# A change to a kernel

A Trainium2 kernel in raw Bass. Each change is traced through the code before it is run; then its result is given, and at the end why.

## The inputs

From the reference program:

~~~python
kernel_name = 'mk_audio_tower_d1_tok_audfeat512_r4_4d97aa'
~~~

The reference program's inputs, by name, type and shape:

~~~text
x: float32 [16, 750, 7]
L0_tok_W: float32 [128, 4680]
L0_tok_b: float32 [128]
L0_attn_W: float32 [128, 128]
L0_ffn_router_w: float32 [16, 128]
L0_ffn_router_b: float32 [16]
L0_ffn_w1: float32 [16, 512, 128]
L0_ffn_b1: float32 [16, 512]
L0_ffn_w2: float32 [16, 128, 512]
L0_ffn_b2: float32 [16, 128]
~~~

## The kernel

This version passes the check below. Parts that the changes do not touch are left out, as marked.

~~~python
from contextlib import ExitStack
import concourse.bass as bass
from concourse import mybir
F32 = mybir.dt.float32
F32R = mybir.dt.float32r
BF16 = mybir.dt.bfloat16
U32 = mybir.dt.uint32
ALU = mybir.AluOpType
ACT = mybir.ActivationFunctionType
AX = mybir.AxisListType
P = 128
B = 16
STEPS = 749
T = 6
LAST = STEPS - (T - 1) * P
C = 8
D = 128
E = 16
FF = 512
# ... lines 20 to 25 stand in the diff
def after(eng, sem, value):
    if not isinstance(value, int) or value > 0:
        eng.wait_ge(sem, value)
class Link:
    def __init__(self, eng, sem, base, per):
        self.eng, self.sem, self.base, self.per, self.n = eng, sem, base, per, 0
    def __call__(self, instruction):
        self.n += 1
        instruction.then_inc(self.sem, 1)
        self.eng.wait_ge(self.sem, self.base + self.n)
    def end(self):
        assert self.n == self.per, (self.n, self.per)
def build(nc, xa, xb, x0, w4, w3x, w3y, tok_b, attn_w, router_w, router_b, w1, b1, w2, b2, out):
    ctx = ExitStack()
    with ctx:
        def sb(name, shape, dt=F32):
            return ctx.enter_context(nc.sbuf_tensor(name, shape, dt))
        def sem(name):
            return ctx.enter_context(nc.semaphore(name))
        BT = B * T
        ident = sb("ident", [P, P])
        ones = sb("ones", [P, P])
        before = sb("before", [P, P + 1])
# ... lines 49 to 57 stand in the diff
        bias0 = sb("bias0", [P, D])
        iota16 = sb("iota16", [P, T, E])
        iotai = sb("iotai", [P, T, E], mybir.dt.int32)
# ... lines 61 to 77 left out
        inc3 = sb("inc3", [P, 2, 512])
        loc3 = sb("loc3", [P, 2, 512])
# ... lines 80 to 84 left out
        rundy = sb("rundy", [P, 2, D])
        hb = sb("hb", [P, T, D])
        h1 = sb("h1", [P, T, D])
        x1 = sb("x1", [P, T, D])
        x1T = sb("x1T", [P, T * P])
        kT = sb("kT", [P, T * P])
# ... lines 91 to 94 left out
        probs = sb("probs", [P, T * P])
        probsT = sb("probsT", [P, T * P])
        st1 = sb("st1", [P, T, 6])
        st2 = sb("st2", [P, T, 6])
        nw = sb("nw", [P, 8, T])
        x2 = sb("x2", [P, T, D])
        x2T = sb("x2T", [P, T * P])
# ... lines 102 to 124 stand in the diff
        w_hi = sem("w_hi")
        consts = sem("consts")
        pchain = sem("pool_chain")
        paths = sem("paths")
        inc2_ready, run2_ready, s2_sum = sem("inc2_ready"), sem("run2_ready"), sem("s2_sum")
        a2_ready = sem("a2_ready")
        inc3_ready, loc3_ready = sem("inc3_ready"), sem("loc3_ready")
        a3_sum, a3_hi, a3_lo = sem("a3_sum"), sem("a3_hi"), sem("a3_lo")
        pack_sum, pack_copied = sem("pack_sum"), sem("pack_copied")
        main_done, weighted = sem("main_done"), sem("weighted")
        rundy_ready, path_sum, h_ready = sem("rundy_ready"), sem("path_sum"), sem("h_ready")
        ch_pre, ch_w, ch_run2, ch_setup = sem("ch_pre"), sem("ch_w"), sem("ch_run2"), sem("ch_setup")
        h_saved, x1_ready, x1T_psum, x1T_ready = sem("h_saved"), sem("x1_ready"), sem("x1T_psum"), sem("x1T_ready")
        k_psum, k_ready, k_ready2 = sem("k_psum"), sem("k_ready"), sem("k_ready2")
        scores, negmax_ready, exp_ready = sem("scores"), sem("negmax_ready"), sem("exp_ready")
        pT_psum, pT_ready, pv_psum, attended = sem("pT_psum"), sem("pT_ready"), sem("pv_psum"), sem("attended")
        ch_ln1, ch_ln2, ch_att = sem("ch_ln1"), sem("ch_ln2"), sem("ch_att")
# ... lines 142 to 160 stand in the diff
            sp.dma_start(xbs[:], xb).then_inc(ld, 16)
            sp.dma_start(x0s[:], x0.broadcast_to([P, B * C])).then_inc(ld, 16)
# ... lines 163 to 168 stand in the diff
            for k, src in enumerate(srcs):
# ... lines 170 to 200 stand in the diff
            link = Link(pool, pchain, 0, N_PC)
            g.memset(ones[:], 1.0).then_inc(consts, 1)
            link(g.memset(bias0[:], 0.0))
            g.memset(v_all[:, B * T * C:], 0.0).then_inc(consts, 1)
            g.memset(a1_all[:, B * T * C:], 0.0).then_inc(consts, 1)
            g.memset(b1_all[:, B * T * C:], 0.0).then_inc(consts, 1)
            g.memset(d1_all[:, B * T * C:], 0.0).then_inc(consts, 1)
            g.memset(carry[:, 0, :], 0.0).then_inc(consts, 1)
            g.memset(run2[:, 0, :], 0.0).then_inc(consts, 1)
            link(g.memset(pack[:, :, 192:256], 0.0))
            g.memset(pack[:, :, 208:209], 1.0).then_inc(consts, 1)
            g.memset(pack[:, :, 232:233], 1.0).then_inc(consts, 1)
            link(g.memset(ident[:], 0.0))
            g.affine_select(out=ident[:], in_=ident[:], compare_op=ALU.not_equal, fill=1.0, base=0,
                            pattern=[[-1, P]], channel_multiplier=1).then_inc(consts, 1)
            link(g.memset(before[:], 1.0))
            g.affine_select(out=before[:], in_=before[:], compare_op=ALU.is_gt, fill=0.0, base=0,
                            pattern=[[1, P + 1]], channel_multiplier=-1).then_inc(consts, 1)
            link(g.memset(upto[:], 1.0))
            g.affine_select(out=upto[:], in_=upto[:], compare_op=ALU.is_ge, fill=0.0, base=0,
                            pattern=[[1, P]], channel_multiplier=-1).then_inc(consts, 1)
# ... lines 222 to 232 stand in the diff
                pool.wait_ge(inc2_ready, b + 1)
                after(pool, s2_sum, b)
                link = Link(pool, ch_run2, b * (T - 2), T - 2)
# ... lines 236 to 241 left out
            def loc3_of(b, i, v):
                pool.wait_ge(a2_ready, b + 1)
                after(pool, a3_sum, 2 * T * b + 2 * i - 2)
                g.tensor_tensor(loc3[:, i % 2, :].rearrange("p (a c) -> p a c", c=C),
                                c2[:, i, :].unsqueeze(2).broadcast_to([P, 64, C]),
                                v[:, i, :].unsqueeze(1).broadcast_to([P, 64, C]),
                                ALU.mult).then_inc(loc3_ready, 1)
            def rundy_of(b, i):
# ... lines 250 to 253 left out
                prev = bias0[:] if i == 0 else rundy[:, i % 2, :]
                g.tensor_tensor(rundy[:, (i + 1) % 2, :], prev, dy[:, i % 2, :], ALU.add)\
                    .then_inc(rundy_ready, 1)
            def save_h(a):
                pool.wait_ge(h_ready, T * a + T)
# ... lines 259 to 270 stand in the diff
                            loc3_of(b, i + 2, v_cur)
                        if i == 2:
                            run2_of(b + 1)
# ... lines 274 to 286 stand in the diff
            for k in range(6):
                act.wait_ge(ldw[k % 2], 16 * (k // 2 + 1))
                a_.activation(w4h[:, k, :], wstage[:, k % 2, :], ACT.Copy).then_inc(w_hi, 1)
            act.wait_ge(consts, N_CONST)
# ... lines 291 to 304 left out
            def packT_of(b, i):
                act.wait_ge(pack_sum, T * b + i + 1)
                a_.activation(packT[:, i % 2, :], psS[:, 0:256], ACT.Copy).then_inc(pack_copied, 1)
            def h_of(b, i):
# ... lines 309 to 312 left out
                a_.activation(hb[:, i, :], psS[:, 0:P], ACT.Copy).then_inc(h_ready, 1)
            def x1T_copy(a):
                act.wait_ge(x1T_psum, a + 1)
                a_.activation(x1T[:], psW[:, 0:T * P], ACT.Copy).then_inc(x1T_ready, 1)
            def k_copy(a):
                act.wait_ge(k_psum, a + 1)
                a_.activation(kT[:], psW[:, 0:T * P], ACT.Copy)
                a_.activation(kk[:, 4:6, :], psW[:, T * P:(T + 2) * P], ACT.Copy).then_inc(k_ready, 1)
# ... lines 321 to 327 left out
            def pT_copy(a, gi):
                n = max(PLACE[q] + (q + 1) * P for q in GROUPS[gi])
                act.wait_ge(pT_psum, 4 * a + gi + 1)
# ... lines 331 to 338 stand in the diff
            def body(b, tok, att, fin):
                a, f = b - 1, b - 2
                if att:
                    h_of(a, T - 1)
                for i in range(T):
                    if tok and i + 1 < T:
                        hi_of(b, i + 1)
                        packT_of(b, i + 1)
                    if tok and i >= 1:
                        h_of(b, i - 1)
                    if i == 0 and fin:
                        x2T_copy(f)
                    if i == 1 and fin:
                        router_exp(f)
                    if att:
                        if i == 0:
                            x1T_copy(a)
                        if i == 1:
                            k_copy(a)
                            exp_of(a, 0)
                        if i >= 2:
                            pT_copy(a, i - 2)
                            if i - 1 < 4:
                                exp_of(a, i - 1)
                if tok:
                    hi_of(b + 1, 0)
                    packT_of(b + 1, 0)
# ... lines 366 to 368 left out
            body(1, True, True, False)
            with act.Fori(2, B) as b:
                body(b, True, True, True)
# ... lines 372 to 391 stand in the diff
                                 xas[:].rearrange("p (b t c) -> p b t c", t=T, c=C), x0b, ALU.subtract))
            dve.wait_ge(paths, 1)
            d.scalar_tensor_tensor(a1_all[:, 0:n0], v_all[:, 0:n0], 0.5, xas[:], ALU.mult, ALU.add).then_inc(paths, 1)
            link(d.tensor_scalar(xbs[:], xas[:], 0.5, None, ALU.mult))
            d.scalar_tensor_tensor(b1_all[:, 0:n0], v_all[:, 0:n0], 1.0 / 6, xbs[:], ALU.mult, ALU.add).then_inc(paths, 1)
            link(d.tensor_scalar(xas[:], xas[:], 1.0 / 6, None, ALU.mult))
            d.scalar_tensor_tensor(d1_all[:, 0:n0], v_all[:, 0:n0], 1.0 / 24, xas[:], ALU.mult, ALU.add).then_inc(paths, 1)
# ... lines 399 to 404 stand in the diff
                d.tensor_tensor(w4l[:, k, :], wstage[:, k % 2, :], w4h[:, k, :].bitcast(F32),
                                ALU.subtract).then_inc(w_split, 1)
            dve.wait_ge(w_split, 6)
            d.tensor_copy(w4l[64:96, 5, :], w4h[64:96, 5, :].bitcast(F32)).then_inc(w_split, 1)
# ... lines 409 to 523 left out
            def attend(a, gi):
# ... lines 525 to 534 left out
                d.tensor_tensor(h1[:, qs[0]:qs[-1] + 1, :], h1[:, qs[0]:qs[-1] + 1, :],
                                x1[:, qs[0]:qs[-1] + 1, :], ALU.add).then_inc(attended, 1)
                link.end()
            def ln2(a):
                dve.wait_ge(attended, 4 * a + 4)
                link = Link(dve, ch_ln2, a * N_LN, N_LN)
                norm(link, st2, h1, x2).then_inc(x2_ready, 1)
# ... lines 542 to 551 left out
            def gates_of(f, link):
                def wide(x):
                    return x.unsqueeze(2).broadcast_to([P, T, E])
# ... lines 555 to 558 left out
                left = pr[:]
                for n in range(2):
                    link(d.tensor_reduce(r6[:, 3 + n, :], left, AX.X, ALU.max))
# ... lines 562 to 576 stand in the diff
                    after(dve, loc3_ready, T * b + 2)
                    after(dve, weighted, 2 * T * b)
                    d.tensor_copy(v_cur[:], v_nxt[:]).then_inc(v_cur_ready, 1)
                    dve.wait_ge(v_cur_ready, b + 1)
                link = None
                for i in range(T):
                    if tok:
                        if i + 1 < T:
                            lo_of(b, i + 1)
                        if i + 2 < T:
                            inc3_of(b, i + 2, v_cur)
                        if i == 2:
                            inc2_of(b + 1)
                        if i == T - 1:
                            a2_of(b + 1)
                            inc3_of(b + 1, 0, v_nxt)
                            inc3_of(b + 1, 1, v_nxt)
                        weigh(b, i, 0)
                    if att and i == 0:
# ... lines 596 to 601 stand in the diff
                        link = router_logits(f)
                    if fin and i == 1:
                        gates_of(f, link)
                    if att and i >= 1:
                        if i >= 2:
                            attend(a, i - 2)
                        if i - 1 < 4:
                            negmax_of(a, i - 1)
                if att:
                    ln2(a)
                if tok:
                    lo_of(b + 1, 0)
# ... lines 614 to 618 left out
            body(0, True, False, False)
            body(1, True, True, False)
            with dve.Fori(2, B) as b:
# ... lines 622 to 643 stand in the diff
            pe.wait_ge(consts, N_CONST)
            def s2_of(b):
                pe.wait_ge(inc2_ready, b + 1)
# ... lines 647 to 663 left out
            def pack_of(b, i):
# ... lines 665 to 668 left out
                t_.transpose(psS[:, P:2 * P], pack[:, i, P:2 * P], ident[:]).then_inc(pack_sum, 1)
# ... lines 670 to 713 left out
            def scores_of(a, gi):
# ... lines 715 to 719 left out
                for q in GROUPS[gi]:
                    base, n = PLACE[q], q * P
# ... lines 722 to 729 left out
            def pT_of(a, gi):
                pe.wait_ge(exp_ready, 4 * a + gi + 1)
                for q in GROUPS[gi]:
                    for k in range(q + 1):
                        c = PLACE[q] + k * P
                        ins = t_.transpose(psW[:, c:c + P], probs[:, c:c + P], ident[:])
                ins.then_inc(pT_psum, 1)
            def pv_of(a, gi):
# ... lines 738 to 743 stand in the diff
                    for k in range(q + 1):
                        c = PLACE[q] + k * P
                        ins = t_.matmul(psO[:, s * D:(s + 1) * D], probsT[:, c:c + P], kk[:, k, :],
                                        start=(k == 0), stop=(k == q))
                ins.then_inc(pv_psum, 1)
            def x2T_of(f):
                pe.wait_ge(x2_ready, f + 1)
# ... lines 751 to 753 left out
            def logits_of(f):
                pe.wait_ge(x2T_ready, f + 1)
                pe.wait_ge(attended, 4 * f + 4)
                for i in range(T):
# ... lines 758 to 763 stand in the diff
                    path_of(a, T - 1)
                for i in range(T):
                    if tok:
                        if i + 1 < T:
                            a3_of(b, i + 1)
                            pack_of(b, i + 1)
                        else:
                            s2_of(b + 1)
                        main_of(b, i, 0)
                        if i >= 1:
                            path_of(b, i - 1)
                    if fin and i == 0:
                        x2T_of(f)
                    if att:
                        if i == 1:
# ... lines 779 to 784 stand in the diff
                        logits_of(f)
                    if att:
                        if i == 0:
                            x1T_of(a)
                        if i >= 2:
                            pv_of(a, i - 2)
                        if 1 <= i < 5:
                            scores_of(a, i - 1)
                if tok:
                    a3_of(b + 1, 0)
                    pack_of(b + 1, 0)
# ... lines 796 to 799 left out
            pe.wait_ge(w_split, 7)
            body(0, True, False, False)
            body(1, True, True, False)
            with pe.Fori(2, B) as b:
                body(b, True, True, True)
# ... lines 805 to 832 stand in the diff
    import concourse.bacc as bacc
    from concourse.bass_utils import run_bass_kernel_spmd
# ... lines 835 to 848 left out
    w1 = np.asarray(L0_ffn_w1).transpose(0, 2, 1)
    w2 = np.asarray(L0_ffn_w2).transpose(0, 2, 1).reshape(E, FF // P, P, D).transpose(0, 2, 1, 3)
    arrays = {
# ... lines 852 to 856 left out
        "w2": w2, "b2": np.asarray(L0_ffn_b2),
    }
    arrays = {k: np.ascontiguousarray(a) for k, a in arrays.items()}
# ... lines 860 to 865 stand in the diff
~~~

## The check

Each version is built for the chip and then run in the instruction-level simulator with its race detector on. The run must end, and the outputs must be finite and agree with the reference within bounds. A version can fail by a data race, a semaphore race, a deadlock, NaN or inf, wrong values, a read of memory that it has not written, or a refusal by the build. The simulator fills memory that was never written with NaN and refuses most reads of bytes that still belong to an earlier tile.

## Change 1, to the kernel above

~~~diff
--- before.py
+++ after.py
@@ -20,6 +20,15 @@
 LH = 4
 EPS = 1e-5
 MASKED = -1e30
+SLOT = 256
+REGION = 12288
+SLOTS = 110
+SLOTX = SLOTS + 2
+ROW = D + 4
+DUMMY = E * REGION
+SPILL = DUMMY + SLOT
+OUT_ROWS = B * STEPS
+assert (2 * OUT_ROWS + E * (SLOT - 1)) // SLOT <= SLOTS and OUT_ROWS + SLOT <= REGION
 MAGIC = float(0x5F3759DF)
 GROUPS = [[0, 1, 2], [3], [4], [5]]
 PLACE = {0: 0, 2: P, 1: 4 * P, 3: 0, 4: 0, 5: 0}
@@ -49,9 +58,6 @@
         upto = sb("upto", [P, P])
         ident16 = sb("ident16", [P, P], BF16)
         future = sb("future", [P, P], BF16)
-        wstage = sb("wstage", [P, 2, 1024])
-        w4h = sb("w4h", [P, 6, 1024], F32R)
-        w4l = sb("w4l", [P, 6, 1024], F32R)
         waT = sb("waT", [P, D])
         rwT = sb("rwT", [P, E])
         rb = sb("rb", [P, E])
@@ -102,23 +108,58 @@
         lg = sb("lg", [P, T, E])
         pr = sb("pr", [P, T, E])
         sel = sb("sel", [P, 3, T, E])
-        r6 = sb("r6", [P, 6, T])
-        h_all = sb("h_all", [P, BT, D])
-        x2T_all = nc.dram_tensor("x2T_all", [P, BT * P], F32).ap()
-        x2T_blk = loc3
-        xl = [sem("x2T_a"), sem("x2T_b")]
-        gates = sb("gates", [P, BT, E])
-        w1s = inc3[:, 0, :]
-        w2s = inc3[:, 1, :].rearrange("p (c d) -> p c d", d=D)
-        b1s = sb("b1s", [P, FF // P])
-        b2s = rundy[:, 1, :]
-        hT = [x[:, 0:512] for x in (x1T, kT, probs, probsT)]
-        yb = rundy[:, 0, :]
+        r6 = sb("r6", [P, 7, T])
+        valid = sb("valid", [P, 1])
+        mask = sb("mask", [P, T, E])
+        runm = sb("runm", [P, T + 1, E])
+        eoff = sb("eoff", [P, T, E])
+        eoffi = sb("eoffi", [P, T, E], mybir.dt.int32)
+        tpos = sb("tpos", [P, T, E])
+        pos = sb("pos", [P, 2, T])
+        posu = sb("posu", [P, 2, T], U32)
+        spill = sb("spill", [P, 2])
+        spilli = sb("spilli", [P, 2], mybir.dt.int32)
+        invalid = sb("invalid", [P, 1])
+        dest = sb("dest", [P, T])
+        desti = sb("desti", [P, T], mybir.dt.int32)
+        xrow = sb("xrow", [P, T, ROW])
+        fill = sb("fill", [P, 2, ROW])
+        filli = sb("filli", [P, 2], mybir.dt.int32)
+        w1_all = sb("w1_all", [P, E, FF])
+        b1_all_e = sb("b1_all_e", [P, E, FF // P])
+        iotaj = sb("iotaj", [P, SLOTX])
+        iotaji = sb("iotaji", [P, SLOTX], mybir.dt.int32)
+        tiles_i = sb("tiles_i", [P, 1], mybir.dt.int32)
+        tiles_f = sb("tiles_f", [P, 2])
+        ind = sb("ind", [P, 2, SLOTX])
+        slot_f = sb("slot_f", [P, 2, SLOTX])
+        slot_i = sb("slot_i", [P, 2, SLOTX], mybir.dt.int32)
+        fillrow = sb("fillrow", [P, E], mybir.dt.int32)
+        xg = sb("xg", [P, 4, 2 * ROW])
+        gate = sb("gate", [P, 2, 2])
+        gtmp = sb("gtmp", [P, 2, 2, 2])
+        destu = sb("destu", [P, 2, 2], U32)
+        b1c = sb("b1c", [P, 2, 4])
+        yr = sb("yr", [P, 2, 2 * D])
+        zero1 = sb("zero1", [P, 2])
+        sorted_x = nc.dram_tensor("sorted_x", [SPILL + B * SLOT, ROW], F32).ap()
+        w1c = [inc3[:, 0, :], inc3[:, 1, :]]
+        xTc = [loc3[:, 0, 0:SLOT], loc3[:, 1, 0:SLOT]]
+        wstage_ctx = ExitStack()
+        wstage = wstage_ctx.enter_context(nc.sbuf_tensor("wstage", [P, 2, 1024], F32))
+        w4h = wstage_ctx.enter_context(nc.sbuf_tensor("w4h", [P, 6, 1024], F32R))
+        w4l = wstage_ctx.enter_context(nc.sbuf_tensor("w4l", [P, 6, 1024], F32R))
+        wstage_ctx.close()
+        w2_all = sb("w2_all", [P, E * (FF // P), D])
+        b2_all = sb("b2_all", [P, E * D])
+        hTc = sb("hTc", [P, 2, 4, SLOT])
         psP = ctx.enter_context(nc.psum_tensor("psP", [P, 2, 512], F32))
         psA = ctx.enter_context(nc.psum_tensor("psA", [P, 2, 512], F32))
         psS = ctx.enter_context(nc.psum_tensor("psS", [P, 512], F32))
         psO = ctx.enter_context(nc.psum_tensor("psO", [P, 512], F32))
         psW = ctx.enter_context(nc.psum_tensor("psW", [P, 1024], F32))
+        psH = [psP[:].rearrange("p a b -> p (a b)"), psA[:].rearrange("p a b -> p (a b)")]
+        psX, psY = psS, [psO[:, 0:2 * D], psW[:, 0:2 * D]]
         ld = sem("loaded_small")
         ldw = [sem("loaded_w_a"), sem("loaded_w_b")]
         w_split = sem("w_split")
@@ -142,19 +183,31 @@
         x2_ready, x2T_psum, x2T_ready, logits = sem("x2_ready"), sem("x2T_psum"), sem("x2T_ready"), sem("logits")
         lg_ready, pr_ready, gates_ready = sem("lg_ready"), sem("pr_ready"), sem("gates_ready")
         ch_fin = sem("ch_fin")
-        h_stored, x2T_stored = sem("h_stored"), sem("x2T_stored")
-        wl, up, gelu, down, acc = sem("w_loaded"), sem("up"), sem("gelu_done"), sem("down"), sem("acc")
-        ups = sem("ups")
-        NH = BT * P // 1024
-        ch_moe = sem("ch_moe")
+        h_stored = sem("h_stored")
+        mask_ready, rank_psum, pos_ready, xrow_ready, scattered = (
+            sem("mask_ready"), sem("rank_psum"), sem("pos_ready"), sem("xrow_ready"), sem("scattered"))
+        spill_ready = sem("spill_ready")
+        ch_pos = sem("ch_pos")
+        counts, tiles_ready, tiles_sum, ind_ready, slot_sum, table = (
+            sem("counts"), sem("tiles_ready"), sem("tiles_sum"), sem("ind_ready"), sem("slot_sum"), sem("table"))
+        ch_tab = sem("ch_tab")
+        filled = sem("filled")
+        wl, wl2 = sem("w1_loaded"), sem("w2_loaded")
+        xg_in = [sem(f"xg_in{k}") for k in range(4)]
+        xT_psum, xT_ready, w1_ready, up, gelu, down = (
+            sem("xT_psum"), sem("xT_ready"), sem("w1_ready"), sem("up"), sem("gelu_done"), sem("down"))
+        meta_ready, y_ready, added, ydum = sem("meta_ready"), sem("y_ready"), sem("added"), sem("y_dummy")
+        ch_y, ch_meta = sem("ch_y"), sem("ch_meta")
         st = sem("stored")
+        rows_seen = sem("rows_seen")
         v_cur_ready, ch_a2 = sem("v_cur_ready"), sem("ch_a2")
         block = ctx.enter_context(nc.Block())
         N_LN = 7 + 12
         N_PRE = 2
-        N_FIN = 17
-        N_PC = 7
-        N_CONST = 15
+        N_FIN = 17 + T
+        N_POS = 10
+        N_PC = 9
+        N_CONST = 23 + 1
         @block.sync
         def _(sp):
             sp.dma_start(xas[:], xa).then_inc(ld, 16)
@@ -163,6 +216,7 @@
             sp.dma_start(waT[:], attn_w).then_inc(ld, 16)
             sp.dma_start(rwT[:], router_w).then_inc(ld, 16)
             sp.dma_start(rb[:], router_b.broadcast_to([P, E])).then_inc(ld, 16)
+            sp.dma_start(b1_all_e[:], b1.rearrange("e p c -> p e c")).then_inc(wl, 16)
             sp.wait_ge(pchain, N_PC)
             sp.dma_start(bias0[0:1, :], tok_b).then_inc(ld, 16)
             srcs = [w4[k * P:(k + 1) * P, :] for k in range(4)] + [w3x, w3y]
@@ -170,31 +224,46 @@
                 if k >= 2:
                     sp.wait_ge(w_split, k - 1)
                 sp.dma_start(wstage[:, k % 2, :], src).then_inc(ldw[k % 2], 16)
+            sp.dma_start(w1_all[:], w1.rearrange("e p f -> p e f")).then_inc(wl, 16)
+            sp.wait_ge(consts, N_CONST)
+            sp.dma_start(out[OUT_ROWS:, :], fill[:, :, 0:D]).then_inc(st, 16)
+            sp.dma_start(sorted_x[DUMMY:DUMMY + SLOT, :].rearrange("(p s) c -> p s c", s=2), fill[:]).then_inc(st, 16)
             def store(f):
-                sp.wait_ge(x2T_ready, f + 1)
-                sp.dma_start(x2T_all[:, bass.ds(f * (T * P), T * P)], x2T[:]).then_inc(x2T_stored, 16)
-                sp.dma_start(h_all[:, bass.ds(f * T, T), :], h1[:]).then_inc(h_stored, 16)
+                sp.wait_ge(x2_ready, f + 1)
+                n = (T - 1) * P
+                sp.dma_start(out[bass.ds(f * STEPS, n), :].rearrange("(t p) d -> p t d", p=P),
+                             h1[:, 0:T - 1, :]).then_inc(h_stored, 16)
+                sp.dma_start(out[bass.ds(f * STEPS + n, LAST), :], h1[0:LAST, T - 1, :]).then_inc(h_stored, 16)
             with sp.Fori(0, B) as f:
                 store(f)
-            sp.wait_ge(x2T_stored, 16 * B)
-            with sp.Fori(0, E) as e:
-                sp.wait_ge(acc, e * BT)
-                sp.dma_start(w1s, w1[bass.ds(e, 1), :, :].rearrange("a p f -> (a p) f")).then_inc(wl, 16)
-                sp.dma_start(w2s, w2[bass.ds(e, 1), :, :, :].rearrange("a p c d -> (a p) c d")).then_inc(wl, 16)
-                sp.dma_start(b1s[:], b1[bass.ds(e, 1), :, :].rearrange("a p c -> (a p) c")).then_inc(wl, 16)
-                sp.dma_start(b2s, b2[bass.ds(e, 1), :].broadcast_to([P, D])).then_inc(wl, 16)
-                with sp.Fori(0, NH) as n:
-                    for u in range(2):
-                        sp.wait_ge(ups, e * NH + n if u == 0 else e * NH + n)
-                        sp.dma_start(x2T_blk[:, u, :], x2T_all[:, bass.ds(n * 1024 + u * 512, 512)]).then_inc(xl[u], 16)
-            sp.wait_ge(acc, E * BT)
-            sp.wait_ge(ch_moe, E * BT * 1)
-            h_view = h_all[:].rearrange("p (b t) d -> p b t d", t=T)
-            for t in range(T):
-                n = P if t < T - 1 else LAST
-                sp.dma_start(out[:, t * P:t * P + n, :].rearrange("b p d -> p b d"),
-                             h_view[0:n, :, t, :]).then_inc(st, 16)
-            sp.wait_ge(st, 16 * T)
+            sp.wait_ge(main_done, 2 * T * B)
+            sp.wait_ge(w_split, 7)
+            sp.dma_start(w2_all[:].rearrange("p (e c) d -> p e (c d)", e=E), w2.rearrange("e p c d -> p e (c d)")).then_inc(wl2, 16)
+            sp.dma_start(b2_all[:], b2.rearrange("(a e) d -> a (e d)", a=1).broadcast_to([P, E * D])).then_inc(wl2, 16)
+            sp.wait_ge(table, 1)
+            for e in range(E):
+                r = sp.value_load(fillrow[0:1, e:e + 1], min_val=0, max_val=DUMMY - SLOT)
+                sp.dma_start(sorted_x[bass.ds(r, SLOT), :].rearrange("(p s) c -> p s c", s=2), fill[:])\
+                    .then_inc(filled, 16)
+            sp.wait_ge(filled, 16 * E)
+            sp.wait_ge(scattered, 16 * 2 * T * B)
+            sp.wait_ge(st, 32)
+            sp.wait_ge(h_stored, 32 * B)
+            def load_slot(j, k):
+                after(sp, xT_psum, j - 3)
+                after(sp, meta_ready, j - 3)
+                r = sp.value_load(slot_i[0:1, 1, bass.ds(j, 1)] if not isinstance(j, int) else slot_i[0:1, 1, j:j + 1],
+                                  min_val=0, max_val=DUMMY)
+                sp.dma_start(xg[:, k, :], sorted_x[bass.ds(r, SLOT), :].rearrange("(p s) c -> p (s c)", s=2))\
+                    .then_inc(xg_in[k], 16)
+            for j in range(4):
+                load_slot(j, j)
+            with sp.Fori(1, (SLOTS + 2) // 4) as n:
+                for k in range(4):
+                    load_slot(n * 4 + k, k)
+            for k in range(4):
+                sp.wait_ge(xg_in[k], 16 * ((SLOTS + 2) // 4))
+            sp.wait_ge(added, 32 * SLOTS)
         @block.gpsimd
         def _(pool):
             g = nc.gpsimd
@@ -222,11 +291,24 @@
             link(g.memset(ident16[:], 0.0))
             g.affine_select(out=ident16[:], in_=ident16[:], compare_op=ALU.not_equal, fill=1.0, base=0,
                             pattern=[[-1, P]], channel_multiplier=1).then_inc(consts, 1)
+            link(g.memset(fill[:], 0.0))
+            g.memset(zero1[:], 0.0).then_inc(consts, 1)
+            g.memset(runm[:, 0, :], 0.0).then_inc(consts, 1)
+            link(g.memset(valid[:], 1.0))
+            g.affine_select(out=valid[:], in_=valid[:], compare_op=ALU.is_gt, fill=0.0, base=LAST,
+                            pattern=[[1, 1]], channel_multiplier=-1).then_inc(consts, 1)
+            g.iota(eoffi[:], [[0, T], [REGION, E]], base=0, channel_multiplier=0).then_inc(consts, 1)
+            g.iota(spilli[:], [[P, 2]], base=SPILL, channel_multiplier=1).then_inc(consts, 1)
+            g.iota(desti[:], [[P, T]], base=0, channel_multiplier=1).then_inc(consts, 1)
+            g.iota(filli[:], [[1, 2]], base=OUT_ROWS, channel_multiplier=2).then_inc(consts, 1)
+            g.iota(iotaji[:], [[1, SLOTX]], base=0, channel_multiplier=0).then_inc(consts, 1)
             link(g.memset(future[:], MASKED))
             g.affine_select(out=future[:], in_=future[:], compare_op=ALU.is_gt, fill=0.0, base=0,
                             pattern=[[1, P]], channel_multiplier=-1).then_inc(consts, 1)
             g.iota(iotai[:], [[0, T], [1, E]], base=0, channel_multiplier=0).then_inc(consts, 1)
             link.end()
+            pool.wait_ge(consts, N_CONST - 1)
+            g.tensor_copy(fill[:, :, D + 3], filli[:]).then_inc(consts, 1)
             pool.wait_ge(consts, N_CONST)
             pool.wait_ge(paths, 4)
             def run2_of(b):
@@ -259,12 +341,22 @@
                 after(pool, x2_ready, a)
                 after(pool, h_stored, a * 16)
                 g.tensor_tensor(h1[:], hb[:], carry[:, 0, 0:1].unsqueeze(2).broadcast_to([P, T, D]), ALU.add).then_inc(h_saved, 1)
-            def body(b, tok, att):
+            def scatter(f, i):
+                for k in range(2):
+                    g.indirect_dma_start(out=sorted_x, out_offset=bass.IndirectOffsetOnAxis(ap=posu[:, k, i:i + 1], axis=0),
+                                         in_=xrow[:, i, :], in_offset=None).then_inc(scattered, 16)
+            def rows_ready(f):
+                pool.wait_ge(pos_ready, f + 1)
+                pool.wait_ge(xrow_ready, f + 1)
+                after(pool, rows_seen, f)
+                g.tensor_tensor(zero1[:, 1:2], zero1[:, 0:1], zero1[:, 0:1], ALU.add).then_inc(rows_seen, 1)
+            def body(b, tok, att, fin):
                 if att:
                     save_h(b - 1)
                 if tok:
                     pool.wait_ge(v_cur_ready, b + 1)
-                    for i in range(T):
+                for i in range(T):
+                    if tok:
                         if i >= 1:
                             rundy_of(b, i - 1)
                         if i + 2 < T:
@@ -274,13 +366,36 @@
                         if i == T - 1:
                             loc3_of(b + 1, 0, v_nxt)
                             loc3_of(b + 1, 1, v_nxt)
+                    if fin and i == 3:
+                        rows_ready(b - 2)
+                    if fin and i >= 3:
+                        scatter(b - 2, 2 * (i - 3))
+                        scatter(b - 2, 2 * (i - 3) + 1)
             run2_of(0)
             loc3_of(0, 0, v_nxt)
             loc3_of(0, 1, v_nxt)
-            body(0, True, False)
-            with pool.Fori(1, B) as b:
-                body(b, True, True)
-            body(B, False, True)
+            body(0, True, False, False)
+            body(1, True, True, False)
+            with pool.Fori(2, B) as b:
+                body(b, True, True, True)
+            body(B, False, True, True)
+            body(B + 1, False, False, True)
+            def add_slot(j, u):
+                pool.wait_ge(y_ready, j + 1)
+                if not isinstance(j, int) or j > 0:
+                    pool.wait_ge(added, j * 32)
+                    pool.wait_ge(ydum, j)
+                g.tensor_tensor(zero1[:, 1:2], zero1[:, 0:1], zero1[:, 0:1], ALU.add).then_inc(ydum, 1)
+                for s in range(2):
+                    g.indirect_dma_start(out=out, out_offset=bass.IndirectOffsetOnAxis(ap=destu[:, u, s:s + 1], axis=0),
+                                         in_=yr[:, u, s * D:(s + 1) * D], in_offset=None,
+                                         compute_op=ALU.add).then_inc(added, 16)
+            pool.wait_ge(rows_seen, B)
+            add_slot(0, 0)
+            add_slot(1, 1)
+            with pool.Fori(1, SLOTS // 2) as n:
+                for u in range(2):
+                    add_slot(n * 2 + u, u)
         @block.scalar
         def _(act):
             a_ = nc.scalar
@@ -331,8 +446,9 @@
                 a_.activation(probsT[:, 0:n], psW[:, 0:n], ACT.Copy).then_inc(pT_ready, 1)
             def x2T_copy(f):
                 act.wait_ge(x2T_psum, f + 1)
-                after(act, x2T_stored, 16 * f)
                 a_.activation(x2T[:], psW[:, 0:T * P], ACT.Copy).then_inc(x2T_ready, 1)
+                after(act, scattered, 16 * 2 * T * f)
+                a_.activation(xrow[:, :, 0:D], x2[:], ACT.Copy).then_inc(xrow_ready, 1)
             def router_exp(f):
                 act.wait_ge(lg_ready, f + 1)
                 a_.activation(pr[:], lg[:], ACT.Exp).then_inc(pr_ready, 1)
@@ -372,20 +488,32 @@
             body(B, False, True, True)
             x2T_copy(B - 1)
             router_exp(B - 1)
-            NBLK = BT * P // 512
-            with act.Fori(0, E) as e:
-                with act.Fori(0, NBLK) as n:
-                    act.wait_ge(wl, 64 * e + 64)
-                    for c in range(4):
-                        act.wait_ge(up, (e * NBLK + n) * 4 + c + 1)
-                        a_.activation(hT[c], psP[:, c % 2, :], ACT.Gelu,
-                                      bias=b1s[:, c:c + 1]).then_inc(gelu, 1)
+            def xT_copy(j, u):
+                act.wait_ge(xT_psum, j + 1)
+                a_.activation(xTc[u], psX[:, 0:SLOT], ACT.Copy).then_inc(xT_ready, 1)
+            def gelu_of(j, u):
+                act.wait_ge(w1_ready, j + 1)
+                for c in range(4):
+                    if c % 2 == 0:
+                        act.wait_ge(up, 2 * j + c // 2 + 1)
+                    ins = a_.activation(hTc[:, u, c, :], psH[u][:, c * SLOT:(c + 1) * SLOT], ACT.Gelu,
+                                        bias=b1c[:, u, c:c + 1])
+                ins.then_inc(gelu, 1)
+            xT_copy(0, 0)
+            for j in range(2):
+                xT_copy(j + 1, (j + 1) % 2)
+                gelu_of(j, j)
+            with act.Fori(1, SLOTS // 2) as n:
+                for u in range(2):
+                    j = n * 2 + u
+                    xT_copy(j + 1, 1 - u)
+                    gelu_of(j, u)
         @block.vector
         def _(dve):
             d = nc.vector
             dve.wait_ge(ld, 16 * 7)
             n0 = B * T * C
-            link = Link(dve, ch_setup, 0, 4)
+            link = Link(dve, ch_setup, 0, 8)
             d.tensor_tensor(v_all[:, 0:n0], xbs[:], xas[:], ALU.subtract).then_inc(paths, 1)
             x0b = x0s[:].rearrange("p (b c) -> p b c", c=C).unsqueeze(2).broadcast_to([P, B, T, C])
             link(d.tensor_tensor(xas[:].rearrange("p (b t c) -> p b t c", t=T, c=C),
@@ -399,6 +527,13 @@
             dve.wait_ge(paths, 4)
             dve.wait_ge(consts, N_CONST)
             link(d.tensor_copy(iota16[:], iotai[:]))
+            d.tensor_copy(eoff[:], eoffi[:])
+            d.tensor_copy(dest[:], desti[:])
+            d.tensor_copy(iotaj[:], iotaji[:])
+            link(d.tensor_copy(spill[:], spilli[:]))
+            link(d.tensor_scalar(invalid[:], valid[:], -1.0, 1.0, ALU.mult, ALU.add))
+            link(d.tensor_scalar(spill[:], spill[:], invalid[:], None, ALU.mult))
+            link(d.tensor_scalar(invalid[:], invalid[:], float(SLOT), None, ALU.mult))
             link.end()
             for k in range(6):
                 dve.wait_ge(w_hi, k + 1)
@@ -562,15 +697,39 @@
                     link(d.tensor_tensor(sel[:, 0, :, :], left, wide(r6[:, 3 + n, :]), ALU.is_lt))
                     link(d.scalar_tensor_tensor(sel[:, 0, :, :], sel[:, 0, :, :], float(E), iota16[:],
                                                 ALU.mult, ALU.add))
-                    link(d.tensor_reduce(r6[:, 5, :], sel[:, 0, :, :], AX.X, ALU.min))
-                    link(d.tensor_tensor(sel[:, 1 + n, :, :], iota16[:], wide(r6[:, 5, :]), ALU.is_equal))
+                    link(d.tensor_reduce(r6[:, 5 + n, :], sel[:, 0, :, :], AX.X, ALU.min))
+                    link(d.tensor_tensor(sel[:, 1 + n, :, :], iota16[:], wide(r6[:, 5 + n, :]), ALU.is_equal))
                     if n == 0:
                         link(d.scalar_tensor_tensor(lg[:], sel[:, 1, :, :], -2.0, pr[:], ALU.mult, ALU.add))
                         left = lg[:]
-                link(d.tensor_tensor(sel[:, 1, :, :], sel[:, 1, :, :], sel[:, 2, :, :], ALU.add))
-                d.tensor_tensor(gates[:, bass.ds(f * T, T), :], sel[:, 1, :, :], pr[:], ALU.mult)\
-                    .then_inc(gates_ready, 1)
+                link(d.tensor_tensor(mask[:], sel[:, 1, :, :], sel[:, 2, :, :], ALU.add))
+                link(d.tensor_scalar(mask[:, T - 1, :], mask[:, T - 1, :], valid[:], None, ALU.mult))
+                for i in range(T):
+                    ins = d.tensor_tensor(runm[:, i + 1, :], runm[:, i, :], mask[:, i, :], ALU.add)
+                    if i < T - 1:
+                        link(ins)
+                ins.then_inc(mask_ready, 1)
                 link.end()
+            def positions(f):
+                link = Link(dve, ch_pos, f * N_POS, N_POS)
+                dve.wait_ge(rank_psum, f + 1)
+                link(d.tensor_tensor(tpos[:], psO[:, 0:T * E].rearrange("p (t e) -> p t e", e=E), eoff[:], ALU.add))
+                for k in range(2):
+                    link(d.tensor_tensor(sel[:, 0, :, :], sel[:, 1 + k, :, :], tpos[:], ALU.mult))
+                    link(d.tensor_reduce(pos[:, k, :], sel[:, 0, :, :], AX.X, ALU.add))
+                last = pos[:, :, T - 1]
+                link(d.tensor_scalar(last, last, valid[:], None, ALU.mult))
+                link(d.tensor_tensor(last, last, spill[:], ALU.add))
+                after(dve, scattered, 16 * 2 * T * f)
+                d.tensor_scalar(posu[:], pos[:], 1.0, None, ALU.mult)
+                link(d.tensor_scalar(spill[:], spill[:], invalid[:], None, ALU.add))
+                d.tensor_copy(xrow[:, :, D], r6[:, 5, :])
+                d.tensor_copy(xrow[:, :, D + 1:D + 3], r6[:, 3:5, :].rearrange("p a t -> p t a"))
+                link(d.tensor_copy(xrow[:, :, D + 3], dest[:]))
+                d.tensor_copy(runm[:, 0, :], runm[:, T, :])
+                link(d.tensor_scalar(dest[:], dest[:], float(STEPS), None, ALU.add))
+                link.end()
+                d.tensor_copy(pos[:, 0, 0:1], pos[:, 0, 0:1]).then_inc(pos_ready, 1)
             def body(b, tok, att, fin):
                 a, f = b - 1, b - 2
                 if tok:
@@ -596,6 +755,8 @@
                         ln1(a)
                     if att and i == 1:
                         k_copy(a)
+                    if fin and i == 2:
+                        positions(f)
                     if tok:
                         weigh(b, i, 1)
                     if fin and i == 0:
@@ -622,22 +783,75 @@
                 body(b, True, True, True)
             body(B, False, True, True)
             gates_of(B - 1, router_logits(B - 1))
-            dve.wait_ge(gates_ready, B)
-            dve.wait_ge(h_stored, 16 * B)
-            NBLK = BT * P // 512
-            with dve.Fori(0, E) as e:
-                with dve.Fori(0, NBLK) as n:
-                    dve.wait_ge(wl, 64 * e + 64)
-                    for c in range(4):
-                        tile = n * 4 + c
-                        dve.wait_ge(down, (e * NBLK + n) + 1)
-                        d.tensor_tensor(yb, psO[:, c * D:(c + 1) * D], b2s, ALU.add).then_inc(ch_moe, 1)
-                        dve.wait_ge(ch_moe, (e * NBLK + n) * 4 + c + 1)
-                        hh = h_all[:, bass.ds(tile, 1), :].rearrange("p a d -> p (a d)")
-                        d.scalar_tensor_tensor(hh, yb,
-                                               gates[:, bass.ds(tile, 1), bass.ds(e, 1)].rearrange("p a c -> p (a c)"),
-                                               hh, ALU.mult, ALU.add).then_inc(acc, 1)
-                        dve.wait_ge(acc, (e * NBLK + n) * 4 + c + 1)
+            positions(B - 1)
+            link = Link(dve, ch_tab, 0, 8)
+            dve.wait_ge(counts, 1)
+            link(d.tensor_scalar(tiles_i[0:E, :], psO[0:E, 0:1], 1.0 / SLOT, (SLOT - 1) / SLOT - 0.5 + 0.5 / SLOT,
+                                 ALU.mult, ALU.add))
+            d.tensor_copy(tiles_f[0:E, 0:1], tiles_i[0:E, :]).then_inc(tiles_ready, 1)
+            link(d.tensor_tensor(fillrow[:], psS[:, 0:E], eoff[:, 0, :], ALU.add))
+            dve.wait_ge(tiles_sum, 1)
+            link(d.tensor_copy(tiles_f[0:E, 1:2], psO[0:E, 16:17]))
+            link(d.tensor_scalar(ind[0:E, 0, :], iotaj[0:E, :], tiles_f[0:E, 1:2], None, ALU.is_ge))
+            d.tensor_scalar(ind[0:E, 1, :], ind[0:E, 0, :], tiles_f[0:E, 0:1], None, ALU.mult).then_inc(ind_ready, 1)
+            dve.wait_ge(slot_sum, 1)
+            link(d.scalar_tensor_tensor(slot_f[:, 1, :], psS[:, SLOTX:2 * SLOTX], -1.0, iotaj[:], ALU.mult, ALU.add))
+            link(d.tensor_scalar(slot_f[:, 0, :], psS[:, 0:SLOTX], float(REGION / SLOT), None, ALU.mult))
+            link(d.tensor_tensor(slot_f[:, 1, :], slot_f[:, 1, :], slot_f[:, 0, :], ALU.add))
+            d.tensor_scalar(slot_i[:, 1, :], slot_f[:, 1, :], float(SLOT), float(DUMMY), ALU.mult, ALU.min)
+            link(d.tensor_scalar(slot_f[:, 0, :], psS[:, 0:SLOTX], float(E - 1), None, ALU.min))
+            link.end()
+            d.tensor_copy(slot_i[:, 0, :], slot_f[:, 0, :]).then_inc(table, 1)
+            dve.wait_ge(table, 1)
+            def w1_of(j, u, ex):
+                after(dve, up, 2 * j - 2)
+                after(dve, gelu, j - 1)
+                d.tensor_scalar(b1c[:, u, :], b1_all_e[:, bass.ds(ex, 1), :].rearrange("p a c -> p (a c)"), 1.0, None, ALU.mult)
+                d.tensor_scalar(w1c[u], w1_all[:, bass.ds(ex, 1), :].rearrange("p a f -> p (a f)"), 1.0, None,
+                                ALU.mult).then_inc(w1_ready, 1)
+            def meta_of(j, u, k):
+                n = j // 4 if isinstance(j, int) else None
+                rows = xg[:, k, :].rearrange("p (s c) -> p s c", s=2)
+                ev = slot_f[:, 0, j:j + 1] if isinstance(j, int) else slot_f[:, 0, bass.ds(j, 1)]
+                after(dve, added, 32 * j - 32)
+                after(dve, y_ready, j - 1)
+                link = Link(dve, ch_meta, j * 1, 1)
+                d.scalar_tensor_tensor(gtmp[:, u, 0, :], rows[:, :, D], ev, rows[:, :, D + 1], ALU.is_equal, ALU.mult)
+                link(d.scalar_tensor_tensor(gtmp[:, u, 1, :], rows[:, :, D], ev, rows[:, :, D + 2], ALU.not_equal, ALU.mult))
+                d.tensor_copy(destu[:, u, :], rows[:, :, D + 3])
+                d.tensor_tensor(gate[:, u, :], gtmp[:, u, 0, :], gtmp[:, u, 1, :], ALU.add).then_inc(meta_ready, 1)
+                link.end()
+            def y_of(j, u, ex):
+                dve.wait_ge(down, j + 1)
+                after(dve, added, 32 * j - 32)
+                dve.wait_ge(meta_ready, j + 1)
+                link = Link(dve, ch_y, j, 1)
+                b2e = b2_all[:, bass.ds(ex * D, D)].unsqueeze(1).broadcast_to([P, 2, D])
+                yy = yr[:, u, :].rearrange("p (s d) -> p s d", s=2)
+                link(d.tensor_tensor(yy, psY[u].rearrange("p (s d) -> p s d", s=2), b2e, ALU.add))
+                for s in range(2):
+                    ins = d.tensor_scalar(yy[:, s, :], yy[:, s, :], gate[:, u, s:s + 1], None, ALU.mult)
+                ins.then_inc(y_ready, 1)
+                link.end()
+            def expert_of(j):
+                return dve.value_load(slot_i[0:1, 0, j:j + 1] if isinstance(j, int) else slot_i[0:1, 0, bass.ds(j, 1)],
+                                      min_val=0, max_val=E - 1)
+            def slot(j, u, k, n):
+                e1_ = expert_of(j + 1)
+                w1_of(j + 1, 1 - u, e1_)
+                dve.wait_ge(xg_in[k], 16 * (n + 1))
+                meta_of(j, u, k)
+                if not isinstance(j, int) or j > 0:
+                    y_of(j - 1, 1 - u, expert_of(j - 1))
+            dve.wait_ge(wl, 32)
+            dve.wait_ge(wl2, 32)
+            w1_of(0, 0, expert_of(0))
+            for j in range(6):
+                slot(j, j % 2, j % 4, j // 4)
+            with dve.Fori(0, (SLOTS - 6) // 4) as n:
+                for k in range(4):
+                    slot(n * 4 + 6 + k, k % 2, (k + 2) % 4, n + 1 + (k + 2) // 4)
+            y_of(SLOTS - 1, 1, expert_of(SLOTS - 1))
         @block.tensor
         def _(pe):
             t_ = nc.tensor
@@ -738,6 +952,7 @@
                 pe.wait_ge(pT_ready, 4 * a + gi + 1)
                 if gi == 0:
                     pe.wait_ge(k_ready2, a + 1)
+                    after(pe, pos_ready, a)
                 else:
                     pe.wait_ge(attended, 4 * a + gi)
                 for s, q in enumerate(GROUPS[gi]):
@@ -758,6 +973,12 @@
                     ins = t_.matmul(psO[:, i * E:(i + 1) * E], x2T[:, i * P:(i + 1) * P], rwT[:],
                                     start=True, stop=True)
                 ins.then_inc(logits, 1)
+            def rank_of(f):
+                pe.wait_ge(mask_ready, f + 1)
+                o = psO[:, 0:T * E]
+                t_.matmul(o, before[:, 0:P], mask[:].rearrange("p t e -> p (t e)"), start=True, stop=False)
+                t_.matmul(o, ones[:], runm[:, 0:T, :].rearrange("p t e -> p (t e)"), start=False, stop=True)\
+                    .then_inc(rank_psum, 1)
             def body(b, tok, att, fin):
                 a, f = b - 1, b - 2
                 if att:
@@ -779,6 +1000,8 @@
                             k_of(a)
                         if i >= 2:
                             pT_of(a, i - 2)
+                    if fin and i == 2:
+                        rank_of(f)
                     if tok:
                         main_of(b, i, 1)
                     if fin and i == 0:
@@ -805,28 +1028,56 @@
             body(B, False, True, True)
             x2T_of(B - 1)
             logits_of(B - 1)
-            pe.wait_ge(x2T_stored, 16 * B)
-            pe.wait_ge(gates_ready, B)
-            NBLK = BT * P // 512
-            with pe.Fori(0, E) as e:
-                with pe.Fori(0, NH) as n2:
-                    pe.wait_ge(wl, 64 * e + 64)
-                    for u in range(2):
-                        done = (e * NBLK + n2 * 2 + u) * 4
-                        pe.wait_ge(xl[u], 16 * (e * NH + n2 + 1))
-                        for c in range(4):
-                            if c >= 2:
-                                pe.wait_ge(gelu, done + c - 1)
-                            ins = t_.matmul(psP[:, c % 2, :], w1s[:, c * P:(c + 1) * P],
-                                      x2T_blk[:, u, :], start=True, stop=True).then_inc(up, 1)
-                        pe.wait_ge(gelu, done + 4)
-                        pe.wait_ge(acc, done)
-                        for s in range(4):
-                            for c in range(4):
-                                ins = t_.matmul(psO[:, s * D:(s + 1) * D], hT[c][:, s * P:(s + 1) * P], w2s[:, c, :],
-                                                start=(c == 0), stop=(c == 3))
-                        ins.then_inc(down, 1)
-                    t_.matmul(psW[:, 0:2], ident[:], ident[:, 0:2], start=True, stop=True).then_inc(ups, 1)
+            rank_of(B - 1)
+            pe.wait_ge(pos_ready, B)
+            t_.matmul(psS[:, 0:E], ones[:], runm[:, 0, :], start=True, stop=True)
+            t_.matmul(psO[0:E, 0:1], runm[:, 0, :], ones[:, 0:1], start=True, stop=True).then_inc(counts, 1)
+            pe.wait_ge(tiles_ready, 1)
+            t_.matmul(psO[0:E, 16:17], upto[0:E, 0:E], tiles_f[0:E, 0:1], start=True, stop=True).then_inc(tiles_sum, 1)
+            pe.wait_ge(ind_ready, 1)
+            t_.matmul(psS[:, 0:2 * SLOTX], ones[0:E, :], ind[0:E, :, :].rearrange("p a j -> p (a j)"),
+                      start=True, stop=True).then_inc(slot_sum, 1)
+            def xT_of(j, u, k, n):
+                pe.wait_ge(xg_in[k], 16 * (n + 1))
+                after(pe, xT_ready, j)
+                for s in range(2):
+                    ins = t_.transpose(psX[:, s * P:(s + 1) * P], xg[:, k, s * ROW:s * ROW + D], ident[:])
+                ins.then_inc(xT_psum, 1)
+            def up_of(j, u):
+                pe.wait_ge(xT_ready, j + 1)
+                pe.wait_ge(w1_ready, j + 1)
+                after(pe, gelu, j - 1)
+                for c in range(4):
+                    ins = t_.matmul(psH[u][:, c * SLOT:(c + 1) * SLOT], w1c[u][:, c * P:(c + 1) * P], xTc[u],
+                                    start=True, stop=True)
+                    if c % 2:
+                        ins.then_inc(up, 1)
+            def down_of(j, u, ex):
+                pe.wait_ge(gelu, j + 1)
+                after(pe, y_ready, j - 1)
+                for s in range(2):
+                    for c in range(4):
+                        ins = t_.matmul(psY[u][:, s * D:(s + 1) * D], hTc[:, u, c, s * P:(s + 1) * P],
+                                        w2_all[:, bass.ds(ex * 4 + c, 1), :].rearrange("p a d -> p (a d)"),
+                                        start=(c == 0), stop=(c == 3))
+                ins.then_inc(down, 1)
+            def expert_of(j):
+                return pe.value_load(slot_i[0:1, 0, j:j + 1] if isinstance(j, int) else slot_i[0:1, 0, bass.ds(j, 1)],
+                                     min_val=0, max_val=E - 1)
+            def slot(j, u, k1, n1):
+                up_of(j, u)
+                xT_of(j + 1, 1 - u, k1, n1)
+                if not isinstance(j, int) or j > 0:
+                    down_of(j - 1, 1 - u, expert_of(j - 1))
+            pe.wait_ge(table, 1)
+            pe.wait_ge(wl2, 32)
+            xT_of(0, 0, 0, 0)
+            for j in range(6):
+                slot(j, j % 2, (j + 1) % 4, (j + 1) // 4)
+            with pe.Fori(0, (SLOTS - 6) // 4) as n:
+                for k in range(4):
+                    slot(n * 4 + 6 + k, k % 2, (k + 3) % 4, n + 1 + (k + 3) // 4)
+            down_of(SLOTS - 1, 1, expert_of(SLOTS - 1))
 def kernel(x, L0_tok_W, L0_tok_b, L0_attn_W, L0_ffn_router_w, L0_ffn_router_b, L0_ffn_w1, L0_ffn_b1,
            L0_ffn_w2, L0_ffn_b2):
     import numpy as np
@@ -860,6 +1111,6 @@
     nc = bacc.Bacc("TRN2", target_bir_lowering=False, num_devices=1)
     aps = {k: nc.dram_tensor(k, a.shape, mybir.dt.from_np(a.dtype), kind="ExternalInput").ap()
            for k, a in arrays.items()}
-    out = nc.dram_tensor("out", (B, STEPS, D), F32, kind="ExternalOutput").ap()
+    out = nc.dram_tensor("out", (OUT_ROWS + SLOT, D), F32, kind="ExternalOutput").ap()
     build(nc, out=out, **aps)
-    return run_bass_kernel_spmd(nc, [arrays], core_ids=[0]).results[0]["out"]
+    return run_bass_kernel_spmd(nc, [arrays], core_ids=[0]).results[0]["out"][:OUT_ROWS].reshape(B, STEPS, D)
~~~

### Trace

**Step 1. Inventory, in diff order.**
- Constants: SLOT 256, REGION 12288, SLOTS 110, SLOTX 112, ROW 132, DUMMY, SPILL, OUT_ROWS.
- SBUF: `h_all` and `gates` leave. `w1_all`, `xrow`, `xg`, `runm`, `pos`, `posu` and others arrive. `w2_all`, `b2_all`, `hTc` reuse the freed `wstage`/`w4h`/`w4l` range.
- PSUM: `psH` on psP/psA, `psX` on psS, `psY` on psO/psW.
- Semaphores: new ones; N_FIN 17+T, N_POS 10, N_PC 9, N_CONST 24.
- sync: `store(f)` now sends `h1` to `out` in two DMAs; then fills and `load_slot`.
- gpsimd: more constants; `save_h` body unchanged; `scatter`, `rows_ready`, `add_slot`.
- scalar: `xrow` copy, `xT_copy`, `gelu_of`.
- vector: setup of 8 links, `gates_of`, `positions`, slot table, slot loop.
- tensor: `rank_of`, a `pos_ready` wait in `pv_of`, slot loop.
- host: `out` gets 256 extra rows.

**Step 2. Constant counts.** The `consts` increments run: ones 1, four path memsets 5, carry 6, run2 7, two pack columns 9, ident 10, before 11, upto 12, ident16 13, zero1 14, runm 15, valid 16, eoffi 17, spilli 18, desti 19, filli 20, iotaji 21, future 22, iotai 23. The `fill` copy waits for 23 and makes 24. `pchain` has seven old links plus `fill` and `valid`, 9. Both agree.

**Step 3. Other Link totals.** Setup: xas, xbs, xas, iota16, spill, invalid, spill, invalid, 8. `gates_of`: the old add becomes `mask`, plus the `valid` product and T-1 `runm` links, so 17+6. `positions`: tpos 1, the k loop 4, `last` 2, spill, xrow D+3, dest, 10. The table has tiles_i, fillrow, tiles_f copy, ind, slot_f three times and a final slot_f, 8. All match.

**Step 4. SBUF space.** Leaving: 49152 + 6144 bytes. Arriving outside the overlay: 32768 for `w1_all`, 4224 for `xg`, 3168 for `xrow`, and about 9.5 KB of small tiles. The overlay needs 32768 + 8192 + 8192 = 49152 within the 57344 of the old weights. Use does not grow. The DMAs into it wait for `main_done` at `2 * T * B` and `w_split` at 7.

**Step 5. Rank matmul and psO.** Can `rank_of(f)` collide with logits or attention in psO? It waits `mask_ready, f + 1`, which follows `gates_of(f)` and so the logits read. `pv_of(a, 0)` then waits `pos_ready` at a = f+1, after `positions(f)` read psO. In the Fori trip b=2: mask_ready 1, rank_psum 1, pos_ready 1, then pv of a=1. Closed by `after(pe, pos_ready, a)`.

**Step 6. Does that add a cycle?** PE in trip b, i=2 needs `gates_of(f)` of DVE i=1, which needs `router_exp(f)` of ACT i=1 and `scattered` at 192f. Those scatters are issued by gpsimd in the previous trip at i=3..5, after `positions(f-1)` of i=2. Every edge points backwards in time; no cycle in the printed lines.

**Step 7. `x2` read by ACT.** The new `xrow` copy reads `x2`, and DVE's `ln2(a)` rewrites it later. `router_exp(f)` follows the copy on ACT and raises `pr_ready`; ScalarE's queue is strict FIFO by the Trainium skill's PSUM page. The line where DVE waits for `pr_ready` is left out; its consumer `gates_of(f)` reads `pr` ahead of `ln2(a)`. Nothing in print contradicts the order.

**Step 8. `h1` across the new store.** `store(f)` waits `x2_ready, f + 1`, then issues
`...h1[:, 0:T - 1, :]).then_inc(h_stored, 16)` and
`...h1[0:LAST, T - 1, :]).then_inc(h_stored, 16)`.
So `h_stored` rises by 32 per batch, and sync later waits with `sp.wait_ge(h_stored, 32 * B)`. The writer that must stay behind is `save_h(a)`, shown as context:
`after(pool, x2_ready, a)`, `after(pool, h_stored, a * 16)`, then `g.tensor_tensor(h1[:], ...)`.
Before the change one `h_stored` increment of 16 went with each batch, so 16a meant that stores 0..a-1 were done. Is it still enough?
- a=0: no wait, nothing stored yet.
- a=1: the wait is 16, while store(0) gives 32. The first DMA alone can fill it while the second still reads `h1[0:109, 5, :]`. Partial increments of both can also add to 16; the Trainium skill's DMA page says that two DMAs in flight sharing a semaphore let a wait pass before either has fully landed.
- a=2: the wait is 32, already given by store(0). Store(1) reads `h1` once `x2_ready` is 2, the same value that releases gpsimd.
- a=15: the wait is 240, met by stores 0..6 and part of 7, while store(14) may be in flight.

**Step 9. Is there another edge?** The sync queue raises only `h_stored` after reading `h1` in the loop. `h_ready` at `T * a + T` comes from ACT and concerns `hb`. `scattered` and `rows_seen` cover `xrow` and `posu`, not `h1`. The old `x2T_stored` wait on ACT is gone and never covered `h1`. Nothing orders the read by store(a-1) before the gpsimd write of `h1`. The overlap is real bytes, a read by DMA against a full-tile write.

**Step 10. The slot phase, briefly.** `load_slot(j)` waits `xT_psum` and `meta_ready` at j-3, the fourth-previous user of xg. `y_of(j)` waits `added` at 32(j-1), so slot j-2's adds from `yr[u]` are done. Loads reach j=111 against 112 columns. `add_slot` serialises the adds by `added` at 32j. `out` receives adds only for data that sync loaded after `h_stored` reached 32B. These close.

**Step 11. Build doubts.** `out[OUT_ROWS:, :]` has shape [256, 128] against `fill[:, :, 0:D]` of [128, 2, 128]; element counts agree at 32768. The Trainium skill does not say whether the builder wants equal shapes. `tiles_i` depends on the float-to-int rounding, equally unstated.

**Step 12. Weighing.** The missing order on `h1` is certain from the printed lines, and it exists from a=1 on every schedule. The same wait at 16 under two DMAs could be named a semaphore race, but at a=2 the wait is met outright and the memory conflict alone remains. A data race between the `h1` store and `save_h` is expected first; the shape doubt and the semaphore reading rank below it.

Verdict before the run: it fails with a data race (chance of passing: 6 in 100).

### Result

The version failed with a semaphore race.

~~~text
SemaphoreRace: Pool (I-676) waits for semaphore $153 h_stored >= 16, which can be met by SP (I-89) (incremented it to 16) and also by SP (I-96) (incremented it to 32): on hardware the wait may pass after either.
~~~

## Trying a fix

Step 8 found the wait; the message names it a semaphore race. Pool's `h_stored >= 16` is `save_h(1)`, SP's increments to 16 and 32 are the two DMAs of `store(0)`. The wait must count both, so `a * 32`; no other printed wait has this slip.

~~~diff
--- before.py
+++ after.py
@@ -340,5 +340,5 @@
                 pool.wait_ge(h_ready, T * a + T)
                 after(pool, x2_ready, a)
-                after(pool, h_stored, a * 16)
+                after(pool, h_stored, a * 32)
                 g.tensor_tensor(h1[:], hb[:], carry[:, 0, 0:1].unsqueeze(2).broadcast_to([P, T, D]), ALU.add).then_inc(h_saved, 1)
             def scatter(f, i):
~~~

At 32a the wait needs every increment of stores 0 to a-1, so both reads of `h1` precede the overwrite. Store a waits for `x2_ready` at a+1, which follows `save_h(a)`, so no uncounted increment can fill the count. No cycle arises, since those stores need only earlier batches. The rounding into `tiles_i`, and the slot phase that a later check may reach first now, remain the risk. Chance of passing: 83 in 100.

The patched version passed the check.

The run confirms the count of 32 per batch; it was not run on a chip. The patch cures the fault and gives up no part of the change, only the unsafe overlap of `save_h(a)` with stores 0 to a-1. The forecast's "which follows `save_h(a)`" likely holds: the DVE lines that would wait for `h_saved` are left out. No other place to mend shows in the printed lines.

## Why change 1 failed

A wait for a count is sound when each increment that it did not count is ordered after the wait or after the increments that it counted. The message reports a breach of that rule. The Trainium skill's page "DMA: Bandwidth & Descriptors" agrees: two DMAs in flight on one semaphore can fill a count before either has fully landed. Before the change one DMA per batch raised `h_stored`. A chip is exposed too: `save_h` may overwrite `h1` while a store still reads it, putting wrong rows in `out`. Whether timing shows it is not run.

The trace in hindsight. Steps 8 and 9 found the lines and the arithmetic; step 12 chose the wrong kind. It set the semaphore race aside because "at a=2 the wait is met outright and the memory conflict alone remains". That is false at a=2 as well: the wait for 32 does not count the increments of store(1), which are ordered neither after the wait nor after the increments of store(0). Moreover a=1 comes first, and step 8 had already written that "The first DMA alone can fill it while the second still reads". In `save_h` the `h_stored` wait stands before `g.tensor_tensor(h1[:], ...)`, so the ambiguous wait is met before that write.

Step 7 rests on a left-out line, the DVE wait for `pr_ready`; the patched version keeps the `x2` read unchanged and passed. The operand shape and rounding doubts of step 11 are also in the patched version, which built and ran. The recounts of steps 2, 3 and 4 hold.

To carry over. When a change splits one DMA into several that increment the same semaphore, recompute every wait on it, in other engines' unchanged lines too. If an increment that a wait does not count is ordered neither after the wait nor after the increments that it counts, expect a semaphore race at that wait; here it was reported ahead of the data race behind it.
